# A change to a kernel

A Trainium2 kernel in raw Bass. Each change is traced through the code before it is run; then its result is given, and at the end why.

## The inputs

From the reference program:

~~~python
kernel_name = 'mk_xattn_ffn_d2_seqx_r4_e6f02d'
~~~

The reference program's inputs, by name, type and shape:

~~~text
x: float32 [64, 128, 512]
ctx_2048: float32 [64, 128, 512]
L0_ffn_w_up: float32 [1024, 512]
L0_ffn_w_down: float32 [512, 1024]
L1_ffn_workspace: float32 [16, 512]
L1_ffn_compete_w: float32 [16, 512]
L1_ffn_compete_b: float32 [16]
L1_ffn_write_w: float32 [512, 512]
L1_ffn_write_b: float32 [512]
L1_ffn_in_proj_w: float32 [1536, 512]
L1_ffn_in_proj_b: float32 [1536]
L1_ffn_out_proj_w: float32 [512, 512]
L1_ffn_out_proj_b: float32 [512]
L1_ffn_ig_w: float32 [1, 512]
L1_ffn_ig_b: float32 [1]
L1_ffn_norm_pre_w: float32 [512]
L1_ffn_norm_post_w: float32 [512]
~~~

## The kernel

This version passes the check below. Parts that the changes do not touch are left out, as marked.

~~~python
from contextlib import ExitStack
import concourse.bass as bass
from concourse import mybir
F32 = mybir.dt.float32
BF16 = mybir.dt.bfloat16
ALU = mybir.AluOpType
ACT = mybir.ActivationFunctionType
AX = mybir.AxisListType
def at_least(eng, sem, count):
    if isinstance(count, int) and count <= 0:
        return
    assert isinstance(count, int) or count.min_val >= 1
    eng.wait_ge(sem, count)
class Held:
    def __init__(self, eng, passed):
        self.eng, self.passed = eng, passed
    def wait_ge(self, sem, count):
        self.eng.wait_ge(sem, count)
        if not isinstance(count, int):
            self.eng.sem_inc(self.passed, 1)
# ... lines 21 to 30 left out
class Step:
    GROUPS, SLOTS = 128, 3
    def __init__(self, turn, k):
        self.turn, self.k = turn, k
    def exists(self, ahead):
        return not isinstance(self.turn, int) or 0 <= self.k + ahead < self.GROUPS
    def group(self, ahead):
        return self.turn * 6 + (self.k + ahead)
    def batch(self, ahead):
        return self.turn * 3 + (self.k + ahead) // 2
    def half(self, ahead):
        return (self.k + ahead) % 2
    def slot(self, ahead):
        return (self.k + ahead) // 2 % self.SLOTS
    def lap(self, ahead):
# ... lines 46 to 59 stand in the diff
    def __init__(self, nc, st, w_upT, w_downT, heads_out, recips, hadamard):
        def sb(name, shape, dt):
            return st.enter_context(nc.sbuf_tensor("w_" + name, shape, dt))
        sem = Semaphores(nc, "w_", st)
        KU, KD = w_upT.shape[0] // 128, w_downT.shape[0] // 128
        NU, ND = w_upT.shape[1], w_downT.shape[1]
        assert KU * NU == KD * ND
# ... lines 67 to 74 left out
        self.identf, self.identb = sb("identf", [128, 128], F32), sb("identb", [128, 128], BF16)
# ... lines 76 to 83 left out
def attention0(nc, x, ctx, ctxT, ident, heads_out, ffn):
    B, C, M = x.shape
    D = 16
    H = C // D
    G = 4
    GROUPS = B * H // G
    NT = M // 128
    KROW = 6 * D
    KALL = KROW + 2
    EPS = 1e-5
    NB = Step.SLOTS
    SCALE = float(D) ** -0.5
    assert GROUPS == Step.GROUPS
    with ExitStack() as st:
        def sb(name, shape, dt):
            return st.enter_context(nc.sbuf_tensor("a_" + name, shape, dt))
        def ps(name, shape, dt):
            return st.enter_context(nc.psum_tensor("a_" + name, shape, dt))
        sem = Semaphores(nc, "a_", st)
# ... lines 103 to 114 left out
        V = [sb(f"V{i}", [128, NT, H, 32], F32) for i in range(NB)]
# ... lines 116 to 120 left out
        identf, identb, had = ffn.identf, ffn.identb, ffn.had
# ... lines 122 to 134 left out
        w_step_done, w_floor_done, w_root_done, w_coef_done = map(sem, ("w_step_done", "w_floor_done", "w_root_done", "w_coef_done"))
# ... lines 136 to 151 left out
        SCORES, TURN = G * NT, 4
# ... lines 153 to 160 left out
        def wait_ring(pe, s, use):
            back, before = (0, use - 3) if use >= 3 else (1, use - 3 + SCORES + 1)
            if before == TURN:
                if s.exists(1 - back):
                    pe.wait_ge(max_rows_done, s.group(1 - back) + 1)
            elif s.exists(-back):
                pe.wait_ge(exp_done, s.group(-back) * SCORES + (before if before < TURN else before - 1) + 1)
        @block.sync
        def _(sp):
# ... lines 170 to 174 left out
            def step(s):
# ... lines 176 to 193 left out
                if s.k == -7:
                    sp.dma_start(identf[:, :], ident).then_inc(ident_loaded, 16)
                    sp.dma_start(had[:, 0:128], ffn.hadamard).then_inc(ident_loaded, 16)
                if s.half(4) == 0 and s.exists(4):
# ... lines 198 to 201 left out
                    at_least(held, scores_filled, (b - (NB - 1)) * (2 * SCORES))
                    if s.k != -4:
                        for n, part in enumerate((0, 0, 1, 1, 0, 2)):
# ... lines 205 to 211 stand in the diff
            sp.wait_ge(q_split_done, B)
            sp.wait_ge(k_split_done, B)
            sp.wait_ge(v_done, B)
# ... lines 215 to 225 left out
        def _(pool):
            pool.memset(neg_half[:, :], -0.5).then_inc(preset, 1)
            pool.wait_ge(preset, 1)
            pool.memset(V[0][:, :, :, D:2 * D], 1.0).then_inc(preset, 1)
# ... lines 230 to 232 left out
            def step(s):
                if s.half(6) == 0 and s.exists(6):
# ... lines 235 to 239 left out
                    link(1, pool.tensor_scalar(var_eps[:, :], mean_var[:, i, 1:2], 1.0, EPS, ALU.mult, ALU.add))
# ... lines 241 to 245 left out
                if s.half(6) == 0 and s.exists(6) and s.k != -6:
# ... lines 247 to 250 left out
                    link(4, pool.tensor_scalar(q[:, 0, :], z[:, :], 1.0, 0.0, ALU.mult, ALU.add))
                    link(5, pool.tensor_tensor(rest[:, 0, :], z[:, :], q[:, 0, :], ALU.subtract))
                    link(6, pool.tensor_scalar(q[:, 1, :], rest[:, 0, :], 1.0, 0.0, ALU.mult, ALU.add))
                    pool.tensor_tensor(q[:, 2, :], rest[:, 0, :], q[:, 1, :], ALU.subtract).then_inc(q_split_done, 1)
                    held.wait_ge(q_split_done, b + 1)
                if s.half(5) == 0 and s.exists(5):
# ... lines 257 to 263 left out
                    link(7, pool.tensor_scalar(k[:, 0, :], c_in[i][:, :], 1.0, 0.0, ALU.mult, ALU.add))
                    link(8, pool.tensor_tensor(rest[:, 1, :], c_in[i][:, :], k[:, 0, :], ALU.subtract))
                    link(9, pool.tensor_scalar(k[:, 1, :], rest[:, 1, :], 1.0, 0.0, ALU.mult, ALU.add))
                    pool.tensor_tensor(k[:, 2, :], rest[:, 1, :], k[:, 1, :], ALU.subtract).then_inc(k_split_done, 1)
                    held.wait_ge(k_split_done, b + 1)
                if s.k == -3:
                    for i in range(1, NB):
                        pool.memset(K[i][KROW:KALL, :, :], 1.0).then_inc(preset, 1)
                        pool.wait_ge(preset, 1 + 2 * i)
                        pool.memset(V[i][:, :, :, D:2 * D], 1.0).then_inc(preset, 1)
                        pool.wait_ge(preset, 2 + 2 * i)
                if s.half(3) == 0 and s.exists(3):
                    b, i = s.batch(3), s.slot(3)
                    held.wait_ge(cT_loaded[i], s.lap(3) * 16 + 16)
# ... lines 278 to 284 stand in the diff
            pool.tensor_tensor(w_root[:, :], w_scale[:, 1:2], w_half[:, :], ALU.pow).then_inc(w_root_done, 1)
        @block.vector
        def _(dve):
            held = Held(dve, dve_passed)
            def step(s):
# ... lines 290 to 322 left out
                if s.k == -5:
                    dve.memset(K[0][KROW:KALL, :, :], 1.0).then_inc(first_ones, 1)
                    dve.wait_ge(ident_loaded, 32)
                    dve.tensor_copy(identb[:, :], identf[:, :]).then_inc(ident_ready, 1)
# ... lines 327 to 329 left out
                if 118 <= s.k:
                    j = s.k - 118
                    dve.wait_ge(w_loaded[j % 4], j // 4 * 16 + 16)
                    dve.tensor_reduce(w_sums[:, j // 4, j % 4:j % 4 + 1], w_in[:, j % 4, :], AX.X, ALU.add,
                                      apply_absolute_value=True).then_inc(w_sums_done, 1)
                if 119 <= s.k < 119 + FIRST:
# ... lines 336 to 342 stand in the diff
            dve.tensor_scalar(w_scale[:, :], w_total[:, :], 1.0 / (128 * ffn.N), 1e-5, ALU.mult, ALU.max).then_inc(w_scale_done, 1)
            dve.wait_ge(w_scale_done, 1)
            dve.reciprocal(w_inv[:, :], w_scale[:, :]).then_inc(w_inv_done, 1)
            dve.wait_ge(w_inv_done, 1)
            for j in range(8):
# ... lines 348 to 350 left out
                dve.tensor_scalar(w_in[:, c, :], w_in[:, c, :], w_inv[:, i:i + 1], ROUND, ALU.mult, ALU.add).then_inc(w_rounded, 1)
# ... lines 352 to 365 left out
        def _(pe):
            def step(s):
                for k in range(SCORES):
# ... lines 369 to 403 left out
                    if s.exists(-1) and k % NT == NT - 1:
# ... lines 405 to 407 left out
                            pe.wait_ge(v_done, s.batch(-1) + 1)
                            at_least(pe, out_copied, g)
                        for j in range(G):
# ... lines 411 to 417 stand in the diff
                for k in range(SCORES):
                    if s.exists(0):
                        g, p = s.group(0), s.half(0)
# ... lines 421 to 424 left out
                    if s.exists(-2) and k == 1:
# ... lines 426 to 428 left out
                        act.activation(out_sb[:, p, :], pv_ps[:, :], ACT.Copy).then_inc(out_copied, 1)
# ... lines 430 to 433 left out
                    if s.exists(1) and k == TURN - 1:
# ... lines 435 to 437 left out
                        act.activation(max_rows[:, p, :], turned(s), ACT.Copy).then_inc(max_rows_done, 1)
# ... lines 439 to 441 left out
                        for t in range(2):
                            act.dma_start(Q[i][KROW + t:KROW + t + 1, p * G:(p + 1) * G, :],
                                          max_rows[t * G * NT:(t + 1) * G * NT, p, :]).then_inc(max_rows_in_Q[p], 16)
# ... lines 445 to 451 stand in the diff
    def exists(self, back):
        return not isinstance(self.turn, int) or 0 <= self.k - back < self.n
    def batch(self, back):
        return self.turn * 8 + (self.k - back)
    def slot(self, back, slots):
        return (self.k - back) % slots
# ... lines 458 to 471 stand in the diff
    CK = C // 128
    up, down, coef = ffn.up, ffn.down, ffn.coef
# ... lines 474 to 478 left out
    identf, identb, had = ffn.identf, ffn.identb, ffn.had
    sums, recip = ffn.sums, ffn.recip
    sums_loaded, recips_stored, recip_done = ffn.sums_loaded, ffn.recips_stored, ffn.recip_done
    with ExitStack() as st:
        def sb(name, shape, dt):
            return st.enter_context(nc.sbuf_tensor("b_" + name, shape, dt))
        sem = Semaphores(nc, "b_", st)
        x_in, o_in, r_in = (first + [sb(n, [128, C], F32)] for first, n in zip(ffn.rows_in, ("x_in3", "o_in3", "r_in3")))
# ... lines 487 to 505 left out
        def ps(name, shape, dt):
            return st.enter_context(nc.psum_tensor("b_" + name, shape, dt))
        zT_ps, t1_ps = ps("zT_ps", [128, CK, 128], F32), ps("t1_ps", [128, C], F32)
        qT_ps, hT_ps = ps("qT_ps", [128, IK, 128], BF16), ps("hT_ps", [128, IK, 128], F32)
        t2_ps, out_ps = ps("t2_ps", [128, I], F32), ps("out_ps", [128, C], F32)
# ... lines 511 to 519 left out
        (shift_done, rnd2_done, q2_done, q2T_filled, q2T_done, out_filled, x2_done, pool_passed, dve_passed, sp_passed) = map(
            sem, ("shift_done", "rnd2_done", "q2_done", "q2T_filled", "q2T_done", "out_filled", "x2_done", "pool_passed", "dve_passed", "sp_passed"))
        block = st.enter_context(nc.Block())
        @block.sync
        def _(sp):
# ... lines 525 to 540 left out
            def step(t):
# ... lines 542 to 555 left out
        def _(pool):
# ... lines 557 to 559 left out
            def step(t):
                if t.exists(2):
                    b, j = t.batch(2), t.slot(2, 8)
                    held.wait_ge(moments_done, b + 1)
                    pool.tensor_scalar(var_eps[:, j:j + 1], mean_var[:, j, 1:2], 1.0, EPS, ALU.mult, ALU.add).then_inc(eps_done, 1)
                if t.exists(2):
# ... lines 566 to 569 left out
                    pool.tensor_scalar(shift[:, j:j + 1], mean_var[:, j, 0:1], rstd[:, j:j + 1], -1.0, ALU.mult, ALU.mult).then_inc(shift_done, 1)
# ... lines 571 to 576 left out
                if t.exists(2):
# ... lines 578 to 582 left out
                    pool.tensor_tensor(zo[:, :, 0], zi[:, :, 0], zi[:, :, 1], ALU.add).then_inc(za_done, 1)
                    pool.tensor_tensor(zo[:, :, 1], zi[:, :, 0], zi[:, :, 1], ALU.subtract).then_inc(za_done, 1)
                if t.exists(2):
# ... lines 586 to 589 left out
                    pool.tensor_tensor(zb[:, i, 0:h], za[:, 0:h], za[:, h:C], ALU.add).then_inc(zb_done, 1)
                    pool.tensor_tensor(zb[:, i, h:C], za[:, 0:h], za[:, h:C], ALU.subtract).then_inc(zb_done, 1)
                if t.exists(0):
# ... lines 593 to 596 left out
                    pool.tensor_tensor(x1[:, j, :], x_in[i][:, :], scaled[:, :], ALU.add).then_inc(x1_done, 1)
            pipeline(pool, B, 3, step, lead=10)
        @block.vector
        def _(dve):
# ... lines 601 to 606 left out
            def step(t):
# ... lines 608 to 612 left out
                if t.exists(3):
# ... lines 614 to 619 left out
                    dve.tensor_tensor(w[:, :, 0], v, s[:, :, 1], ALU.add).then_inc(ua_done, 1)
# ... lines 621 to 650 left out
                if t.exists(3):
# ... lines 652 to 655 left out
                    dve.tensor_tensor(u[i][:, 0:h].rearrange("p k d -> p (k d)"), ua[:, 0:I // 2], ua[:, I // 2:I], ALU.add).then_inc(u_done, 1)
# ... lines 657 to 671 left out
                if t.exists(6):
# ... lines 673 to 676 left out
                    dve.scalar_tensor_tensor(x2[:, i, :], out_ps[:, :], out_mul[:, j:j + 1], x1[:, j, :], ALU.mult, ALU.add).then_inc(x2_done, 1)
# ... lines 678 to 689 left out
        def _(pe):
            def step(t):
# ... lines 692 to 719 left out
                if t.exists(6):
                    b, i = t.batch(6), t.slot(6, 2)
                    pe.wait_ge(q2_done, b + 1)
                    pe.wait_ge(q1T_done, min(b + 4, B) if isinstance(b, int) else b + 4)
# ... lines 724 to 744 left out
        def _(act):
            def step(t):
                if t.exists(2):
# ... lines 748 to 750 left out
                    act.activation(q1[:, i, :], rnd1[:, :], ACT.Copy, bias=-ROUND).then_inc(q1_done, 1)
                if t.exists(4):
# ... lines 753 to 755 left out
                    act.activation(rnd2[:, i, :], t2_ps[:, :], ACT.Copy, scale=mul2[:, j:j + 1], bias=ROUND).then_inc(rnd2_done, 1)
# ... lines 757 to 760 left out
                if t.exists(4):
# ... lines 762 to 764 left out
                    act.activation(out_mul[:, j:j + 1], v2[:, j:j + 1], ACT.Copy, scale=kd[:, j:j + 1]).then_inc(out_mul_done, 1)
                if t.exists(0):
                    b, i, j = t.batch(0), t.slot(0, 2), t.slot(0, 8)
                    act.wait_ge(shift_done, b + 1)
# ... lines 769 to 779 left out
                if t.exists(4):
# ... lines 781 to 783 left out
                    act.activation(q2[:, i, :], rnd2[:, i, :], ACT.Copy, bias=-ROUND).then_inc(q2_done, 1)
# ... lines 785 to 792 left out
                if t.exists(1):
# ... lines 794 to 796 left out
                    act.activation(rnd1[:, :], t1_ps[:, :], ACT.Copy, scale=mul1[:, j:j + 1], bias=ROUND).then_inc(rnd1_done, 1)
                if t.exists(0):
# ... lines 799 to 801 left out
                    act.activation(zT[i][:, :, :], zT_ps[:, :, :], ACT.Copy).then_inc(zT_done, 1)
            pipeline(act, B, 5, step, lead=10)
class WorkspaceState:
    def __init__(self, nc, st, x, ident, workspace, compete_wT, compete_b, write_wT, write_b, wq, wkT, wvT, in_proj_cols,
                 out_wT, out_b, pre_cols, norm_post):
        def sb(name, shape, dt=F32):
            return st.enter_context(nc.sbuf_tensor("d_" + name, shape, dt))
        sem = Semaphores(nc, "d0_", st)
        C = x.shape[2]
        S, CK, NB = 16, C // 128, 8
        self.x = x
        self.identf = sb("identf", [128, 128])
# ... lines 814 to 837 left out
        self.z_part_done, self.z_square_done, self.x_ms_done, self.x_r_done = map(
            sem, ("z_part_done", "z_square_done", "x_ms_done", "x_r_done"))
        self.small = [(self.identf[:, :], ident), (self.cw_in[:, :, :], compete_wT.rearrange("(c p) s -> p c s", p=128)),
# ... lines 841 to 851 left out
def causal_attention(nc, x, ctx, ctxT, ident, after, causal_cols, x_out, w):
    B, T, C = x.shape
    H, D = 16, 32
    G = 128 // D
    CK = C // 128
    SCALE = float(D) ** -0.5
    EPS, NEXT_EPS = 1e-5, 1e-6
    with ExitStack() as st:
        def sb(name, shape, dt):
            return st.enter_context(nc.sbuf_tensor("c_" + name, shape, dt))
        def ps(name, shape, dt):
            return st.enter_context(nc.psum_tensor("c_" + name, shape, dt))
        sem = Semaphores(nc, "c_", st)
# ... lines 865 to 870 left out
        V = [sb(f"V{i}", [128, C], F32) for i in range(4)]
        neg_max, bias = sb("neg_max", [128, 2, H], F32), sb("bias", [128, 2, H], F32)
        P = sb("P", [128, 2, H, 128], F32)
        sums = sb("sums", [128, 4, H], F32)
# ... lines 875 to 880 stand in the diff
        after_sb, far = sb("after_sb", [128, 128], F32), sb("far", [128, 128], F32)
        farb = sb("farb", [128, 128], BF16)
# ... lines 883 to 889 stand in the diff
        v_loaded = [sem(f"v_loaded{i}") for i in range(4)]
        x3_stored = [sem(f"x3_stored{i}") for i in range(2)]
        preset, stats_done, moments_done, eps_done, rstd_done, z_done = map(
# ... lines 893 to 900 stand in the diff
        block = st.enter_context(nc.Block())
        @block.sync
        def _(sp):
            sp.dma_start(identf[:, :], ident).then_inc(const_in, 16)
# ... lines 905 to 908 left out
            def step(t):
                if t.exists(0):
# ... lines 911 to 915 left out
                    at_least(held, s_filled, (b - 1) * CK)
                    for h in range(G):
                        sp.dma_start(KD[i][h * D:(h + 1) * D, :, h % 2, :],
# ... lines 919 to 925 stand in the diff
                    held.wait_ge(x3_done, b + 1)
                    sp.dma_start(x_out[b], x3[:, i, :]).then_inc(x3_stored[i], 16)
                if 48 <= t.k < 53:
# ... lines 929 to 938 left out
            pipeline(sp, B, 5, step, ahead=16)
# ... lines 940 to 942 left out
        def _(pool):
# ... lines 944 to 949 left out
            def step(t):
                if t.exists(4):
                    b, i, j = t.batch(4), t.slot(4, 2), t.slot(4, 4)
                    held.wait_ge(o_sum_done, b + 1)
                    pool.tensor_tensor(o_norm[:, :].rearrange("p (h d) -> p h d", d=D), o_sum[:, i].rearrange("p (h d) -> p h d", d=D),
                                       recip[:, j].unsqueeze(2).to_broadcast([128, H, D]), ALU.mult).then_inc(o_norm_done, 1)
                    held.wait_ge(o_norm_done, b + 1)
                    at_least(held, x3_stored[i], t.lap(4, 2) * 16)
                    pool.tensor_tensor(x3[:, i, :], o_norm[:, :], x_in[:, t.slot(4, 8), :], ALU.add).then_inc(x3_done, 1)
                    held.wait_ge(x3_done, b + 1)
                if t.exists(0):
                    b, i = t.batch(0), t.slot(0, 2)
                    held.wait_ge(moments_done, b + 1)
                    pool.tensor_scalar(var_eps[:, :], mean_var[:, i, 1:2], 1.0, EPS, ALU.mult, ALU.add).then_inc(eps_done, 1)
# ... lines 964 to 973 left out
                if t.k == 64:
                    pool.wait_ge(w.moments_done, 8)
                    pool.tensor_scalar(w.var_eps[:, :], w.moments[:, :, 1], 1.0, EPS, ALU.mult, ALU.add).then_inc(w.eps_done, 1)
# ... lines 977 to 983 left out
                    pool.tensor_scalar(w.x_ms[:, :], w.z_square[:, :], 1.0, NEXT_EPS, ALU.mult, ALU.add).then_inc(w.x_ms_done, 1)
# ... lines 985 to 987 left out
            pipeline(pool, B, 5, step, ahead=8)
        @block.vector
        def _(dve):
            dve.wait_ge(const_in, 48)
            dve.tensor_copy(identb[:, :], identf[:, :]).then_inc(const_ready, 1)
            dve.wait_ge(far_turned, 1)
            dve.tensor_scalar(farb[:, :], bank_a[:, 0, :], -2.0 ** 120, None, ALU.mult).then_inc(const_ready, 1)
            held = Held(dve, dve_passed)
            def step(t):
                for c in range(CK):
# ... lines 998 to 1007 left out
                    if t.exists(4) and c == 0:
                        b, i, j = t.batch(4), t.slot(4, 2), t.slot(4, 4)
                        dve.wait_ge(masked_done, b + 1)
                        dve.scalar_tensor_tensor(total[:, j, :], masked[:, j, :], cols[:, 2:3], sums[:, j, :], ALU.mult, ALU.add).then_inc(total_done, 1)
                        dve.wait_ge(total_done, b + 1)
                        at_least(dve, o_norm_done, b - 3)
                        dve.reciprocal(recip[:, j, :], total[:, j, :]).then_inc(recip_done, 1)
                        dve.wait_ge(recip_done, b + 1)
# ... lines 1016 to 1022 stand in the diff
                        dve.tensor_copy(PT[i][:, c * G:(c + 1) * G, :], pT_ps[0][:, :, :]).then_inc(pT_even_done, 1)
                    if t.exists(3) and c == 1:
                        b, j = t.batch(3), t.slot(3, 4)
                        dve.wait_ge(masked_done, b + 1)
                        dve.wait_ge(mv_filled, b + 1)
                        at_least(dve, o_sum_done, b)
                        dve.tensor_tensor(masked_v[:, :].rearrange("p (h d) -> p h d", d=D), bank_a[:, :, :].rearrange("p c (g d) -> p (c g) d", d=D),
                                          masked[:, j].unsqueeze(2).to_broadcast([128, H, D]), ALU.mult).then_inc(masked_v_done, 1)
# ... lines 1031 to 1038 left out
                if t.k == 57:
# ... lines 1040 to 1042 left out
                    dve.tensor_tensor(w.ws_first[:, :], w.ws_in[:, :], w.write_b_row[:, :], ALU.add).then_inc(w.const_ready, 1)
# ... lines 1044 to 1070 left out
            pipeline(dve, B, 5, step, ahead=8)
        @block.tensor
        def _(pe):
            pe.wait_ge(const_in, 48)
            pe.transpose(bank_a[:, 0, :], after_sb[:, :], identf[:, :]).then_inc(far_turned, 1)
            pe.wait_ge(const_ready, 2)
            def step(t):
                for c in range(CK):
# ... lines 1079 to 1093 left out
                    if t.exists(3):
                        b, i = t.batch(3), t.slot(3, 2)
                        pe.wait_ge(exp_done, b * H + (c + 1) * G)
                        at_least(pe, (pT_even_done, pT_odd_done)[c % 2], b * 2 + c // 2)
                        for g in range(G):
                            last = pe.transpose(pT_ps[c % 2][:, g, :], P[:, i, c * G + g, :], identf[:, :])
# ... lines 1100 to 1105 stand in the diff
                        pe.wait_ge(qT_done, min(b + 2, B) if isinstance(b, int) else b + 2)
                        pe.matmul(bank_a[:, :, :], after_sb[:, :], V[t.slot(3, 4)][:, :], start=True, stop=True).then_inc(mv_filled, 1)
                    if t.exists(1) and c == 2:
# ... lines 1109 to 1111 left out
                        for k in range(CK):
                            last = pe.transpose(bank_a[:, k, :], z[:, i, k * 128:(k + 1) * 128], identf[:, :])
                        last.then_inc(qT_filled, 1)
            def products(t, back, c):
                b, i = t.batch(back), t.slot(back, 2)
                if c == 0:
                    at_least(pe, o_sum_done, b)
# ... lines 1119 to 1128 stand in the diff
            act.wait_ge(const_in, 48)
            def step(t):
                for c in range(CK):
                    if t.exists(3) and c % 2 == 1:
                        b, i = t.batch(3), t.slot(3, 2)
                        act.wait_ge(pT_filled, b * CK + c + 1)
                        act.activation(PT[i][:, c * G:(c + 1) * G, :], pT_ps[1][:, :, :], ACT.Copy).then_inc(pT_odd_done, 1)
                    if t.exists(1) and c == 2:
# ... lines 1137 to 1139 left out
                        act.activation(qT[i][:, :, :], bank_a[:, :, :], ACT.Copy).then_inc(qT_done, 1)
                    if t.exists(2):
                        b, i = t.batch(2), t.slot(2, 2)
                        act.wait_ge(bias_done, b * CK + c + 1)
                        if c == 0:
# ... lines 1145 to 1156 stand in the diff
    def __init__(self, q, k, back):
        self.q, self.k = q, k - back
    def exists(self):
        return not isinstance(self.q, int) or 0 <= self.k < self.UNITS
    def n(self):
        return self.q * 4 + self.k
    def pair(self):
        return self.k % 2
    def second(self):
        return self.k % 4 >= 2
    def turn(self):
        return self.q + self.k // 4
# ... lines 1169 to 1180 stand in the diff
    S, K, H = 16, 4, 8
    D = C // H
    CK = C // 128
    NB = 8
    EPS, NORM_EPS = 1e-6, 1e-5
    SCALE = float(D) ** -0.5
    FAR = 3.0e38
    with ExitStack() as st:
        def sb(name, shape, dt=F32):
            return st.enter_context(nc.sbuf_tensor("d_" + name, shape, dt))
        def ps(name, shape, dt=F32):
            return st.enter_context(nc.psum_tensor("d_" + name, shape, dt))
        sem = Semaphores(nc, "d_", st)
        identf, cw_in, cw, pre_col, cb_col, bias_cols = w.identf, w.cw_in, w.cw, w.pre_col, w.cb_col, w.bias_cols
# ... lines 1195 to 1245 left out
        (sc_filled, sc_done, sc_max_done, sc_sub_done, sc_exp_done, sc_sum_done, sc_inv_done, att_done, attT_filled, attT_done) = map(
            sem, ("sc_filled", "sc_done", "sc_max_done", "sc_sub_done", "sc_exp_done", "sc_sum_done", "sc_inv_done", "att_done",
                  "attT_filled", "attT_done"))
        (vo_filled, vo_done, xb_filled, y_done, y_sq_done, y_ms_done, y_r_done, final_done) = map(
# ... lines 1250 to 1257 left out
        assert len(USES) % 3 == 0
# ... lines 1259 to 1267 left out
        def _(sp):
# ... lines 1269 to 1272 left out
            def step(f, u, after):
                if u.exists() and u.second():
                    i = u.pair()
                    def load_first(b):
                        held.wait_ge(out_stored[b % 4], u.eight() * 32 + (b // 4 * 16 + 16))
                        sp.dma_start(x_first[:, b % 4, :], x[u.eight() * NB + b]).then_inc(x_first_loaded[b % 4], 16)
                    def store(b):
                        held.wait_ge(out_ready, u.eight() * NB + (b + 3))
                        sp.dma_start(x_out[u.eight() * NB + b], x_first[:, b % 4, :]).then_inc(out_stored[b % 4], 16)
                    for b in range(4):
                        load_first(b)
                    for b in range(NB):
                        if not isinstance(u.q, int):
                            held.wait_ge(y_done, u.n() * NB + (b + 1))
                            sp.dma_start(X[i][:, b, :], x[(u.eight() + 2) * NB + b]).then_inc(x_loaded[i][b // 4], 16)
                        if b >= 1:
                            store(b - 1)
                        if 3 <= b < NB - 1:
                            load_first(b + 1)
                    store(NB - 1)
            units(sp, step)
# ... lines 1294 to 1296 left out
        def _(pool):
            held = Held(pool, pool_passed)
            def rms(sq, ms, r, ms_done, r_done, count, cols):
                pool.tensor_scalar(ms, sq, 1.0 / C, EPS, ALU.mult, ALU.add).then_inc(ms_done, 1)
# ... lines 1301 to 1303 left out
            def step(f, u, after):
                if f.exists() and not f.second() and f.k != 0:
                    e = f.eight()
                    held.wait_ge(moments_done, e * NB + NB)
                    pool.tensor_scalar(var_eps[:, :], moments[:, :, 1], 1.0, NORM_EPS, ALU.mult, ALU.add).then_inc(eps_done, 1)
# ... lines 1309 to 1319 left out
                    pool.tensor_scalar(x_ms[:, :], z_square[:, :], 1.0, EPS, ALU.mult, ALU.add).then_inc(x_ms_done, 1)
# ... lines 1321 to 1323 left out
                if f.exists() and f.second():
                    n = f.n()
                    held.wait_ge(x_sq_done, f.eight() * NB + NB)
# ... lines 1327 to 1336 left out
                for b in range(NB):
# ... lines 1338 to 1343 left out
                    if f.exists() and b == 6:
                        n = f.n()
                        held.wait_ge(ws_done, n + 1)
                        pool.tensor_tensor(ws_base[f.pair()][:, :], ws[f.pair()][:, :], write_b_row[:, :], ALU.add).then_inc(ws_base_done, 1)
# ... lines 1348 to 1352 left out
            def add_first(u, b):
                m = u.eight() * NB + b
                held.wait_ge(final_done, u.n() * NB + (b + 1))
                held.wait_ge(x_first_loaded[b % 4], (u.eight() * 2 + (b // 4 + 1)) * 16)
                pool.tensor_tensor(x_first[:, b % 4, :], out_sb[:, b % 2, :], x_first[:, b % 4, :], ALU.add).then_inc(out_ready, 1)
# ... lines 1358 to 1368 left out
        def _(dve):
            held = Held(dve, dve_passed)
            LINKS = 6
            def moments_of(f, half):
                e = f.eight()
                dve.wait_ge(x_loaded[f.pair()][half], f.turn() * 64 + 64)
# ... lines 1375 to 1382 left out
            def step(f, u, after):
# ... lines 1384 to 1386 left out
                def softmax(half):
# ... lines 1388 to 1392 left out
                    dve.tensor_tensor(sc[:, half, :], SC[half][:, :], s_bias[:, half * 4:half * 4 + 4].rearrange("p b c s -> p (b c s)"),
                                      ALU.add).then_inc(sc_done, 1)
# ... lines 1395 to 1398 left out
                def softmax_sum(half):
                    n = u.n()
                    dve.wait_ge(sc_exp_done, n * 2 + (half + 1))
                    dve.tensor_reduce(sc_sum[:, half, :], sc_exp[:, half].rearrange("p (h s) -> p h s", s=S), AX.X, ALU.add).then_inc(sc_sum_done, 1)
# ... lines 1403 to 1405 left out
                def residual(b):
# ... lines 1407 to 1409 left out
                    dve.tensor_tensor(y[:, b % 2, :], xb_ps[b % 2][:, :], X[u.pair()][:, b, :], ALU.add).then_inc(y_done, 1)
                def final(b):
                    m = u.n() * NB + b
                    dve.wait_ge(y_r_done, m + 1)
                    if u.second():
                        dve.wait_ge(out_ready, u.eight() * NB + (b + 1))
# ... lines 1416 to 1419 left out
                def normalise(batches):
                    dve.wait_ge(rstd_done, f.eight() + 1)
# ... lines 1422 to 1424 left out
                first = f.exists() and not f.second() and f.k != 0
# ... lines 1426 to 1445 left out
                if f.exists():
                    n = f.n()
                    held.wait_ge(lg_filled, n + 1)
                    dve.tensor_scalar(lg[:, 0:128], F[U_LG % 3][:, 0:128], cb_col[:, :], None, ALU.add).then_inc(lg_done, 1)
# ... lines 1450 to 1485 left out
                if f.exists():
# ... lines 1487 to 1492 left out
                    dve.tensor_tensor(ws_sum[:, :], F[U_WR % 3][:, :], base[:, :], ALU.add).then_inc(ws_sum_done, 1)
# ... lines 1494 to 1508 left out
                if f.exists():
# ... lines 1510 to 1512 left out
                    dve.tensor_tensor(kd[:, :, :, :], F[U_K % 3][:, :].rearrange("p (c b s) -> p c b s", c=CK, s=S),
                                      bias_cols[:, 1].unsqueeze(2).unsqueeze(3).to_broadcast([128, CK, NB, S]), ALU.add).then_inc(kd_done, 1)
# ... lines 1515 to 1518 left out
                if f.exists():
                    dve.wait_ge(kv_filled, n * 2 + 2)
                    at_least(dve, vo_filled, (n - 1) * NB)
                    for h in range(2):
                        r = slice(h * D, (h + 1) * D)
                        dve.tensor_tensor(vd[f.pair()][r, :, :, h, :], F[U_V % 3][r, :].rearrange("p (c b s) -> p c b s", c=CK, s=S),
                                          bias_cols[r, 2].unsqueeze(2).unsqueeze(3).to_broadcast([D, CK, NB, S]), ALU.add).then_inc(vd_done, 1)
# ... lines 1526 to 1529 left out
        def _(pe):
            pe.wait_ge(const_ready, 10)
            def step(f, u, after):
# ... lines 1533 to 1570 left out
                if f.exists():
# ... lines 1572 to 1574 left out
                    for b in range(NB):
                        if not f.second():
                            pe.wait_ge(z_done, f.eight() * NB + (b + 1))
# ... lines 1578 to 1602 left out
                if f.exists():
                    ft = bank(pe, f, U_LG)
                    pe.wait_ge(lr_done, n + 1)
                    pe.transpose(ft[:, 0:128], lr[:, :, :].rearrange("p b s -> p (b s)"), identf[:, :]).then_inc(lg_filled, 1)
# ... lines 1607 to 1612 left out
                if f.exists():
                    ft = bank(pe, f, U_WT)
                    pe.wait_ge(w_top_done, n * 2 + 2)
                    pe.transpose(ft[:, 0:128], w_top[:, :], identf[:, :]).then_inc(wT_filled, 1)
# ... lines 1617 to 1684 left out
        def _(act):
            act.wait_ge(small_in, 16 * (7 + 2 * NB))
            def step(f, u, after):
                def values(b):
# ... lines 1689 to 1691 left out
                    act.activation(VO[b % 2][:, :], vo_ps[:, :], ACT.Copy).then_inc(vo_done, 1)
# ... lines 1693 to 1698 left out
                def copy_att(half):
                    act.wait_ge(attT_filled, u.n() * 2 + (half + 1))
                    at_least(act, xb_filled, (u.n() - 1) * NB + (half * 4 + 4))
                    act.activation(attT[half][:, :, :], SC[half][:, :].rearrange("p (b t) -> p b t", b=4), ACT.Copy).then_inc(attT_done, 1)
# ... lines 1703 to 1710 left out
                if f.exists():
                    n, i = f.n(), f.pair()
                    for b in range(NB):
# ... lines 1714 to 1716 left out
                        act.activation(XT[i][:, :, b, :], F[(U_XT + b) % 3][:, :].rearrange("p (c t) -> p c t", c=CK), ACT.Copy).then_inc(xT_done, 1)
# ... lines 1718 to 1729 left out
                if f.exists():
                    act.wait_ge(lt_filled, n + 1)
                    at_least(act, l_filled, n)
                    act.activation(lt[:, :], F[U_LT % 3][:, 0:256], ACT.Copy).then_inc(lt_done, 1)
# ... lines 1734 to 1747 left out
                if f.exists():
                    for half in range(2):
                        act.wait_ge(g_filled, n * 2 + (half + 1))
                        at_least(act, gT_filled, (n - 1) * 2 + (half + 1))
                        act.activation(g[:, half, :], F[(U_G + half) % 3][:, :], ACT.Copy).then_inc(g_done, 1)
# ... lines 1753 to 1757 left out
                if f.exists():
# ... lines 1759 to 1761 left out
                    if f.second():
                        act.wait_ge(x_sq_done, f.eight() * NB + NB)
# ... lines 1764 to 1768 left out
                if f.exists():
                    act.wait_ge(wsT_filled, n + 1)
                    at_least(act, kv_filled, n * 2)
                    act.activation(wsT[:, :, :], F[U_WST % 3][:, :].rearrange("p (c r) -> p c r", c=CK), ACT.Copy).then_inc(wsT_done, 1)
# ... lines 1773 to 1775 left out
                if f.exists():
                    act.wait_ge(bias_filled, n * 2 + 2)
                    at_least(act, sc_done, n * 2)
                    for h in range(2):
                        act.activation(s_bias[:, :, :, h * S:(h + 1) * S].rearrange("p b c s -> p c b s"),
                                       (vo_ps, xb_ps[0])[h][:, :].rearrange("p (c b s) -> p c b s", c=CK, b=NB), ACT.Copy).then_inc(bias_done, 1)
                    for c in range(CK):
# ... lines 1783 to 1785 left out
                        for h in range(2):
                            act.activation(A[:, c, :, :, h * S:(h + 1) * S].rearrange("p b c s -> p c b s"),
                                           (F[(U_A + c - 1 + h) % 3] if c % 2 else SC[h])[:, :].rearrange("p (c b s) -> p c b s", c=CK, b=NB), ACT.Copy).then_inc(a_done, 1)
            units(act, step)
def decoder(nc, x, ctx, ctxT, ident, hadamard, after, causal_cols, w_upT, w_downT, workspace, compete_wT, compete_b,
            write_wT, write_b, wq, wkT, wvT, in_proj_cols, out_wT, out_b, pre_cols, norm_post, out):
    B, T, C = x.shape
# ... lines 1793 to 1805 left out
def kernel(**inputs):
# ... lines 1807 to 1812 left out
    B, T, C = x.shape
# ... lines 1814 to 1842 left out
~~~

## The check

Each version is built for the chip and then run in the instruction-level simulator with its race detector on. The run must end, and the outputs must be finite and agree with the reference within bounds. A version can fail by a data race, a semaphore race, a deadlock, NaN or inf, wrong values, a read of memory that it has not written, or a refusal by the build. The simulator fills memory that was never written with NaN and refuses most reads of bytes that still belong to an earlier tile.

## Change 1, to the kernel above

~~~diff
--- before.py
+++ after.py
@@ -46,14 +46,8 @@
         return self.turn + (self.k + ahead) // 6
     def pair(self, ahead):
         return self.turn * 3 + (self.k + ahead) // 2
-def run_steps(eng, first, loop_from, loop_to, last, body):
-    assert (loop_to - loop_from) % 6 == 0
-    for k in range(first, loop_from):
-        body(Step(0, k))
-    with eng.Fori(0, (loop_to - loop_from) // 6) as turn:
-        for k in range(6):
-            body(Step(turn, loop_from + k))
-    for k in range(loop_to, last + 1):
+def run_steps(eng, first, last, body):
+    for k in range(first, last + 1):
         body(Step(0, k))
 ROUND = 1.5 * 2.0 ** 23
 class FfnState:
@@ -205,7 +199,7 @@
                             sp.dma_start(Q[i][n * D:(n + 1) * D, :, :], q_split[:, i, part, :]).then_inc(Q_loaded[i], 16)
                     for n, part in enumerate((0, 1, 0, 1, 2, 0)):
                         sp.dma_start(K[i][n * D:(n + 1) * D, :, :], k_split[:, i, part, :]).then_inc(K_loaded[i], 16)
-            run_steps(sp, -8, 2, 116, 126, step)
+            run_steps(sp, -8, 126, step)
             for b in range(FIRST):
                 sp.wait_ge(ffn.recip_done, b + 1)
                 sp.dma_start(ffn.recips[b], ffn.recip[:, b, :]).then_inc(ffn.recips_stored[b], 16)
@@ -278,7 +272,7 @@
                     at_least(held, pv_done, (b - (NB - 1)) * (2 * NT))
                     pool.tensor_scalar(V[i][:, :, :, 0:D], cT_in[i][:, :].rearrange("p (t h d) -> p t h d", t=NT, d=D), 1.0, 0.0,
                                        ALU.mult, ALU.add).then_inc(v_done, 1)
-            run_steps(pool, -6, 4, 118, 126, step)
+            run_steps(pool, -6, 126, step)
             pool.memset(w_half[:, :], 0.5).then_inc(preset, 1)
             pool.wait_ge(preset, 1 + 2 * NB)
             pool.wait_ge(w_scale_done, 1)
@@ -336,7 +330,7 @@
                     b = s.k - 119
                     dve.wait_ge(ffn.sums_loaded[b], 16)
                     dve.reciprocal(ffn.recip[:, b, :], ffn.sums[:, b, :]).then_inc(ffn.recip_done, 1)
-            run_steps(dve, -7, 1, 115, 125, step)
+            run_steps(dve, -7, 125, step)
             dve.wait_ge(w_total_filled, 1)
             dve.tensor_reduce(w_total[:, :], max_ps[0][:, 0, 0:8].rearrange("p (i j) -> p i j", i=2), AX.X, ALU.add).then_inc(w_total_done, 1)
             dve.wait_ge(w_total_done, 1)
@@ -411,7 +405,7 @@
                             last = pe.matmul(pv_ps[32 * j:32 * j + 32, :], V[i][:, t, p * G + j, :], P[p][j][:, t, :],
                                              start=(t == 0), stop=(t == NT - 1))
                         last.then_inc(pv_done, 1)
-            run_steps(pe, -2, 2, 122, 128, step)
+            run_steps(pe, -2, 128, step)
         @block.scalar
         def _(act):
             def step(s):
@@ -445,7 +439,7 @@
             act.wait_ge(q_split_done, 1)
             for n, part in enumerate((0, 0, 1, 1, 0, 2)):
                 act.dma_start(Q[0][n * D:(n + 1) * D, :, :], q_split[:, 0, part, :]).then_inc(Q_loaded[0], 16)
-            run_steps(act, -1, 4, 124, 129, step)
+            run_steps(act, -1, 129, step)
 class At:
     def __init__(self, turn, k, n):
         self.turn, self.k, self.n = turn, k, n
@@ -458,14 +452,7 @@
     def lap(self, back, slots):
         return self.turn * (8 // slots) + (self.k - back) // slots
 def pipeline(eng, n, depth, body, lead=8, ahead=0):
-    assert n % 8 == 0 and depth <= lead + 1
-    turns = (n - ahead - lead) // 8
-    for k in range(lead):
-        body(At(0, k, n))
-    with eng.Fori(0, turns) as turn:
-        for k in range(lead, lead + 8):
-            body(At(turn, k, n))
-    for k in range(lead + 8 * turns, n + depth):
+    for k in range(n + depth):
         body(At(0, k, n))
 def ternary_ffn(nc, x, ffn, x_out):
     B, T, C = x.shape
@@ -875,6 +862,7 @@
         masked = sb("masked", [128, 4, H], F32)
         total, recip = sb("total", [128, 4, H], F32), sb("recip", [128, 4, H], F32)
         PT = [sb(f"PT{i}", [128, H, 128], F32) for i in range(2)]
+        oT = sb("oT", [128, 2, CK, 128], F32)
         masked_v, o_sum, o_norm = sb("masked_v", [128, C], F32), sb("o_sum", [128, 2, C], F32), sb("o_norm", [128, C], F32)
         x3 = sb("x3", [128, 2, C], F32)
         identf, identb = sb("identf", [128, 128], F32), sb("identb", [128, 128], BF16)
@@ -883,7 +871,7 @@
         cols = sb("cols", [128, 3], F32)
         s_ps = ps("s_ps", [128, 2, 2, 512], F32)
         pT_ps = [ps(f"pT_ps{i}", [128, G, 128], F32) for i in range(2)]
-        bank_a, bank_b = ps("bank_a", [128, CK, 128], F32), ps("bank_b", [128, C], F32)
+        bank_a, bank_b = ps("bank_a", [128, CK, 128], F32), ps("bank_b", [128, CK, 128], F32)
         const_in, const_ready, far_turned = sem("const_in"), sem("const_ready"), sem("far_turned")
         x_loaded = [sem(f"x_loaded{i}") for i in range(2)]
         k_loaded = [sem(f"k_loaded{i}") for i in range(2)]
@@ -893,8 +881,8 @@
             sem, ("preset", "stats_done", "moments_done", "eps_done", "rstd_done", "z_done"))
         qT_filled, qT_done, s_filled, max_done, bias_done, exp_done, masked_done = map(
             sem, ("qT_filled", "qT_done", "s_filled", "max_done", "bias_done", "exp_done", "masked_done"))
-        pT_filled, pT_even_done, pT_odd_done, o_filled, mv_filled, shift_done = map(
-            sem, ("pT_filled", "pT_even_done", "pT_odd_done", "o_filled", "mv_filled", "shift_done"))
+        pT_filled, pT_even_done, pT_odd_done, oT_filled, oT_done, o_filled, mv_filled = map(
+            sem, ("pT_filled", "pT_even_done", "pT_odd_done", "oT_filled", "oT_done", "o_filled", "mv_filled"))
         total_done, recip_done, masked_v_done, o_sum_done, o_norm_done, x3_done = map(
             sem, ("total_done", "recip_done", "masked_v_done", "o_sum_done", "o_norm_done", "x3_done"))
         sp_passed, pool_passed, dve_passed = map(sem, ("sp_passed", "pool_passed", "dve_passed"))
@@ -919,7 +907,7 @@
                                      ctxT[b].rearrange("(c r) k -> r c k", r=128)[h * D:(h + 1) * D]).then_inc(k_loaded[i], 16)
                 if t.exists(1):
                     b, i = t.batch(1), t.slot(1, 4)
-                    at_least(held, o_filled, b - 3)
+                    at_least(held, oT_filled, b - 3)
                     sp.dma_start(V[i][:, :], ctx[b]).then_inc(v_loaded[i], 16)
                 if t.exists(4):
                     b, i = t.batch(4), t.slot(4, 2)
@@ -1016,7 +1004,7 @@
                         dve.wait_ge(o_filled, b + 1)
                         dve.wait_ge(masked_v_done, b + 1)
                         at_least(dve, o_norm_done, b - 1)
-                        dve.tensor_tensor(o_sum[:, i, :], bank_b[:, :], masked_v[:, :], ALU.add).then_inc(o_sum_done, 1)
+                        dve.tensor_tensor(o_sum[:, i, :], bank_b[:, :, :].rearrange("p c d -> p (c d)"), masked_v[:, :], ALU.add).then_inc(o_sum_done, 1)
                     if t.exists(3) and c % 2 == 0:
                         b, i = t.batch(3), t.slot(3, 2)
                         dve.wait_ge(pT_filled, b * CK + c + 1)
@@ -1100,6 +1088,12 @@
                         last.then_inc(pT_filled, 1)
                         if c > 0:
                             products(t, 3, c - 1)
+                    if t.exists(4) and c == 0:
+                        b, i = t.batch(4), t.slot(4, 2)
+                        pe.wait_ge(oT_done, b + 1)
+                        for k in range(CK):
+                            last = pe.transpose(bank_b[:, k, :], oT[:, i, k, :], identf[:, :])
+                        last.then_inc(o_filled, 1)
                     if t.exists(3) and c == 0:
                         b = t.batch(3)
                         pe.wait_ge(v_loaded[t.slot(3, 4)], t.lap(3, 4) * 16 + 16)
@@ -1119,10 +1113,10 @@
                 pe.wait_ge((pT_even_done, pT_odd_done)[c % 2], b * 2 + c // 2 + 1)
                 for g in range(G):
                     h = c * G + g
-                    last = pe.matmul(bank_b[:, h * D:(h + 1) * D], PT[i][:, h, :], V[t.slot(back, 4)][:, h * D:(h + 1) * D],
+                    last = pe.matmul(bank_b[g * D:(g + 1) * D, c, :], V[t.slot(back, 4)][:, h * D:(h + 1) * D], PT[i][:, h, :],
                                      start=True, stop=True)
                 if c == CK - 1:
-                    last.then_inc(o_filled, 1)
+                    last.then_inc(oT_filled, 1)
             pipeline(pe, B, 5, step)
         @block.scalar
         def _(act):
@@ -1145,12 +1139,21 @@
                             at_least(act, pT_filled, (b - 1) * CK)
                             at_least(act, total_done, b - 3)
                         for g in range(G):
+                            if g == 2 and c == CK - 1 and t.exists(3):
+                                turn_out(t)
                             h = c * G + g
                             act.activation(P[:, i, h, :], s_ps[:, c % 2, g // 2, g % 2 * 128:g % 2 * 128 + 128], ACT.Exp, scale=SCALE, bias=bias[:, i, h:h + 1],
                                            accum_out=sums[:, t.slot(2, 4), h:h + 1]).then_inc(exp_done, 1)
                         if c == CK - 1:
                             at_least(act, masked_v_done, b - 3)
                             act.activation(masked[:, t.slot(2, 4), :], bias[:, i, :], ACT.Exp, bias=cols[:, 1:2]).then_inc(masked_done, 1)
+                if t.exists(3) and not t.exists(2):
+                    turn_out(t)
+            def turn_out(t):
+                b, i = t.batch(3), t.slot(3, 2)
+                act.wait_ge(oT_filled, b + 1)
+                at_least(act, o_filled, b - 1)
+                act.activation(oT[:, i], bank_b[:, :, :], ACT.Copy).then_inc(oT_done, 1)
             pipeline(act, B, 5, step)
 class Unit:
     UNITS = 16
@@ -1169,12 +1172,7 @@
     def eight(self):
         return self.turn() * 2 + self.pair()
 def units(eng, body):
-    for k in range(2):
-        body(Unit(0, k, 0), Unit(0, k, 1), Unit(0, k, -1))
-    with eng.Fori(0, 3) as q:
-        for k in range(2, 6):
-            body(Unit(q, k, 0), Unit(q, k, 1), Unit(q, k, -1))
-    for k in range(14, 17):
+    for k in range(Unit.UNITS + 1):
         body(Unit(0, k, 0), Unit(0, k, 1), Unit(0, k, -1))
 def workspace_ffn(nc, x, w, x_out):
     B, T, C = x.shape
~~~

### Trace

1. The diff, hunk by hunk.
- `run_steps` loses its `Fori` and runs every k with turn 0. The five calls drop `loop_from` and `loop_to`.
- `pipeline` becomes `for k in range(n + depth)` with turn 0. This reaches `ternary_ffn` and `causal_attention`.
- `causal_attention` gains `oT`, [128, 2, 4, 128] F32, and `bank_b` is reshaped to [128, CK, 128]. Semaphores `oT_filled` and `oT_done` are added and `shift_done` goes.
- SP's V reload waits `oT_filled` in place of `o_filled`.
- DVE's `o_sum` reads `bank_b` flattened.
- PE's products write transposed output, and a block of four transposes refills `bank_b`.
- ACT gets `turn_out`, which copies `bank_b` to `oT`.
- `units` loses its `Fori` and becomes k = 0..16 with q = 0.

2. `run_steps` by hand. On SP the old form ran -8..1, then (116-2)/6 = 19 turns covering 2..115, then 116..126. The new one runs -8..126. With turn 0, `group(ahead)` is k + ahead, which old turn T with k = 2 + r also gave as 6T + 2 + r. Pool's loop covered 4..117 and DVE's 1..114, so the guards `s.k == -3` and `118 <= s.k` select the same steps. `exists` now tests `0 <= k + ahead < 128`. Every old loop step lay inside that range for the printed offsets: at Pool, k = 117 with offset 6 gives 123. The same groups are worked.

3. `pipeline` by hand. For lead 8 the old loop ran steps 8.. in eights and the tail resumed at lead + 8*turns, so the set is again 0..n+depth-1. The line `min(b + 2, B) if isinstance(b, int) else b + 2` now takes the `min` branch. With b + 2 <= B the value is unchanged, and near the end it caps correctly. `Held.wait_ge` now never does `sem_inc(self.passed, 1)`, because all counts are integers. Whether any left-out line waits on a `passed` semaphore cannot be seen.

4. Shapes of the new products. `matmul(bank_b[g*D:(g+1)*D, c, :], V[...][:, h*D:(h+1)*D], PT[i][:, h, :])` contracts 128 keys, has M = 32 and N = 128, and its output starts at partition 0, 32, 64 or 96. That is legal. The Trainium skill's PSUM page makes the zero region the bank times the written quadrant and clears bits only, so four `start=True` groups in different quadrants, each a single matmul, leave one another's data intact. Transposing `oT[:, i, k, :]` gives columns k*128 + g*32 + d = h*32 + d, the layout `o_sum` wants. `bank_b` is 4*128*4 = 2048 bytes, one bank. The values are right.

5. Do the three users of `bank_b` collide? For batch b, the last product increments `oT_filled` to b+1. ACT waits `oT_filled, b + 1`, copies, and increments `oT_done`. PE waits `oT_done, b + 1` before transposing and increments `o_filled`, and DVE waits `o_filled, b + 1`. The first product of b+1 waits `at_least(pe, o_sum_done, b)` with its own b, that is b+1. The chain is complete.

6. Reuse of `oT` and V. ACT writing `oT[:, b % 2]` waits `o_filled` >= b-1, so batch b-2 has been read out. Batches 0 and 1 need no wait. V has four slots: SP loading batch b waits `oT_filled` >= b-3, meaning batch b-4 is finished. Its mask matmul was issued earlier on PE, and matmuls complete in program order. This holds too.

7. Can `turn_out` deadlock? At ACT step k, c = 3, before exp g = 2, it waits for batch k-3's last product. Its odd PT copy is issued earlier in the same ACT iteration. The call of `products` for c = 3 stands in left-out lines. PE's printed wait at step k+1, c = 0 is `exp_done` >= (k-2)*8... but H is 16, so it is (k-2)*16 + 4, and ACT has by then issued 14 exps of batch k-2. No cycle is visible. The hidden score waits cannot be judged. In the tail `t.exists(3) and not t.exists(2)` runs `turn_out` once, for batch B-1. A hidden use of `shift_done` cannot be ruled out, and none is printed. `oT` adds 4096 bytes per partition; the total cannot be formed.

8. `units`. The old form ran k = 0, 1, then three turns of k = 2..5, then 14..16. The new one runs k = 0..16 with q = 0. For k = 6, `eight()` is (6//4)*2 + 0 = 2, the same as turn 1 with k = 2. The indices survive. Does the body ask anything else of q?

9. It does. SP's step has `if not isinstance(u.q, int):` guarding `held.wait_ge(y_done, ...)` and `sp.dma_start(X[i][:, b, :], x[(u.eight() + 2) * NB + b]).then_inc(x_loaded[i][b // 4], 16)`. In the old code the seconds inside the loop were u.k = 2, 3 for q = 0..2, that is eights 0..5. They loaded eights 2..7 and left out the two tail eights. In the new code u.q is always the integer 0, so the guard is false on every one of the 17 steps and no such DMA is emitted.

10. Who needs those loads? `moments_of` waits `dve.wait_ge(x_loaded[f.pair()][half], f.turn() * 64 + 64)`. For eights 0 and 1 turn is 0 and the target is 64, four DMAs of 16 per half. For eight 2, f.k = 4, turn is 1, pair 0, and the target is 128. The old guarded loads after eight 0 brought exactly b = 0..3 times 16 = 64 more. Now the count rests at 64 unless the hidden prologue loads more. A prologue that did so would have overwritten eight 0, and with the loop's loads doubled every count in the passing code, so it covers only the first two eights.

11. What follows. DVE stops at eight 2's moments. Pool's `moments_done` >= 24 is never met, PE's `z_done` for eight 2 is never met, and the later stores stop. Nothing releases DVE, so it waits for ever.

12. Weighing. The unrolling in attention and the transposed output path close on printed waits, the riskiest being ACT's read of `bank_b`, closed by `oT_filled`. The missing X reload in the workspace stage is certain on every schedule and starves a wait before any stale value can be used. The forecast is a hang, with hidden build trouble or a hidden order around `turn_out` as the lesser possibilities.

Verdict before the run: it deadlocks (chance of passing: 4 in 100).

### Result

The version deadlocked.

~~~text
DeadlockException: Deadlock detected!
simulate(): machine quiescent with 8 timeline(s) still parked — deadlock:
  Core 0: DVE is stuck at I-48913 (EventSemaphore, just before kernel.py:1377): d0_x_loaded0_0 (Sem104) is 64 and must be >= 128. Everything found on this core that adds to it has run; SP I-35715 (DMACopy, kernel.py:926) is the last in program order.
  Core 0: PL is stuck at I-47331 (TensorScalarPtr, kernel.py:1306): d0_moments_done (Sem109) is 16 and must be >= 24. DVE I-48919 (BNStatsAggregate, kernel.py:1380) would add 1, but comes 5 instructions after I-48913, where DVE is stuck; 47 more instructions would add to it.
  Core 0: ACT is stuck at I-56343 (Activation, kernel.py:1785): d_a_filled (Sem158) is 30 and must be >= 32. PE I-51749 (Matmult, kernel.py:1678) would add 2, but comes 8 instructions after I-51741, where PE is stuck; 48 more instructions would add to it.
  Core 0: PE is stuck at I-51741 (EventSemaphore, just before kernel.py:1678): d_vd_done (Sem155) is 6 and must be >= 8. DVE I-48928 (TensorTensor, kernel.py:1522) would add 1, but comes 10 instructions after I-48913, where DVE is stuck; 25 more instructions would add to it.
  Core 0: SP is stuck at I-46852 (DMACopy, kernel.py:1279): d_out_ready (Sem125) is 10 and must be >= 11. PL I-47368 (TensorTensor, kernel.py:1355) would add 1, but comes 20 instructions after I-47331, where PL is stuck; 55 more instructions would add to it.
~~~

## Trying a fix

Steps 9 and 10 found this fault: DVE waits for `d0_x_loaded0_0` >= 128 at 64, because `not isinstance(u.q, int)` is now always false. A repair must restore SP's reload for eights 0 to 5 only, by testing the eight's number.

~~~diff
--- before.py
+++ after.py
@@ -1281,5 +1281,5 @@
                         load_first(b)
                     for b in range(NB):
-                        if not isinstance(u.q, int):
+                        if u.eight() + 2 < Unit.UNITS // 2:
                             held.wait_ge(y_done, u.n() * NB + (b + 1))
                             sp.dma_start(X[i][:, b, :], x[(u.eight() + 2) * NB + b]).then_inc(x_loaded[i][b // 4], 16)
~~~

The seconds with u.k = 2, 3, 6, 7, 10 and 11 again load eights 2 to 7, and the last two load nothing past `x`. Each half gains 64 per turn, as DVE's target asks, and `y_done` guards each overwritten batch as before. The risk is a fault behind the hang: a left-out test on an integer index, or a race or wrong value in the new `oT` path, whose printed waits close. Chance of passing: 86 in 100.

The patched version passed the check.

The patched version passed; it was not run on a chip. That bears out the reloads for eights 2 to 7 and their `y_done` waits. The patch cures the fault: it adds no order beyond the waits that the `Fori` version had, and it gives up nothing of the unrolling or of the `oT` path. One other printed guard is of the same kind: `Held.wait_ge` emits `sem_inc(self.passed, 1)` only for a count that is not an integer, so those increments vanish from the unrolled steps too. No printed line waits on a `passed` semaphore, and the patched version passed without them. The hunks passed together, and none was tested alone.

## Why change 1 failed

The deciding rule is in the code: an instruction guarded by a Python type test exists only where that test is true at build time. Before the change the `Fori` in `units` made `u.q` a runtime value in every step that had to reload, and left it an integer in the last two steps with `u.second()`, which had nothing to reload.

A chip would hang too, since no instruction supplies the missing increments; the Trainium skill's page "Debugging Trainium Hangs" names unsatisfiable semaphore waits as a cause.

The trace in hindsight. The forecast was right. Step 9 decided it by evaluating the type guard under the new `units`, and step 10 gave the count and the target that the message prints.

Step 10 goes wrong in "doubled every count": one extra prologue set of four DMAs per half would add 64 to each count, so 128 would become 192. Its conclusion about the prologue rested on left-out lines; the message confirms it for `x_loaded[0][0]`, the count that decides.

Steps 3 and 7 left doubts on hidden `passed` waits, the last `products` call, the score waits and `shift_done`. The patched version passes with all of that unchanged, so the check finds no fault there. The trace named no second fault as certain, and none appeared.

To carry over. When a runtime loop is unrolled into Python, search every body for tests such as `isinstance(u.q, int)` that stood for "inside the loop", and recount the increments each guarded block supplied against the later waits.
